# A change to a kernel

A Trainium2 kernel in raw Bass. Each change is traced through the code before it is run; then its result is given, and at the end why.

## The inputs

From the reference program:

~~~python
kernel_name = 'mk_seq_postln_d1_jaxref_r4_a7640d'
_drawn_inputs = setup_inputs
def setup_inputs(seed: int=0):
    np.random.seed(seed)
    _w = jnp.asarray
    def _L0_attn_setup():
        import jax, jax.numpy as jnp
        import numpy as np
        B, S, D, H = (2, 512, 512, 16)
        HD = D // H
        key = jax.random.key(seed)
        kx, kq, kk, kv, ko = jax.random.split(key, 5)
        scale = 1.0 / np.sqrt(D)
        return {'x': jax.random.normal(kx, (B, S, D), dtype=jnp.float32), 'wq': jax.random.normal(kq, (D, D), dtype=jnp.float32) * scale, 'wk': jax.random.normal(kk, (D, D), dtype=jnp.float32) * scale, 'wv': jax.random.normal(kv, (D, D), dtype=jnp.float32) * scale, 'wo': jax.random.normal(ko, (D, D), dtype=jnp.float32) * scale}
    _L0_attn_in = _L0_attn_setup()
    def _L0_ffn_setup():
        import jax, jax.numpy as jnp
        import numpy as np
        RANK = 64
        SCALING = 1.0 / RANK
        TEMPERATURE = 1.0
        key = jax.random.key(seed)
        k_x, k_a, k_b, k_w = jax.random.split(key, 4)
        B_, S, D = (4, 512, 512)
        E, R, O = (8, RANK, 512)
        x = jax.random.normal(k_x, (B_, S, D), dtype=jnp.float32)
        A = jax.random.normal(k_a, (E, R, D), dtype=jnp.float32) * (1.0 / np.sqrt(D))
        Bw = jax.random.normal(k_b, (E, O, R), dtype=jnp.float32) * 0.02
        Wr = jax.random.normal(k_w, (E, D), dtype=jnp.float32) * (1.0 / np.sqrt(D))
        br = jnp.zeros((E,), dtype=jnp.float32)
        return {'x': x, 'A': A, 'B': Bw, 'Wr': Wr, 'br': br}
    _L0_ffn_in = _L0_ffn_setup()
    _d = {'L0_attn_x': _L0_attn_in['x'], 'L0_attn_wq': _L0_attn_in['wq'], 'L0_attn_wk': _L0_attn_in['wk'], 'L0_attn_wv': _L0_attn_in['wv'], 'L0_attn_wo': _L0_attn_in['wo'], 'L0_ffn_A': _L0_ffn_in['A'], 'L0_ffn_B': _L0_ffn_in['B'], 'L0_ffn_Wr': _L0_ffn_in['Wr'], 'L0_ffn_br': _L0_ffn_in['br']}
    _x0 = _d['L0_attn_x']
    _d['L0_attn_x'] = jax.random.normal(jax.random.fold_in(jax.random.key(seed), 1), (4, 1024, 512), dtype=_x0.dtype)
    del _x0
    return _d
def setup_inputs(seed=0):
    import zlib
    import numpy as np
    out = dict(_drawn_inputs(seed))
    spreads = {'L0_ffn_br': (0.0, 0.8)}
    factors = {'L0_ffn_A': 8.0, 'L0_ffn_B': 8.0, 'L0_ffn_Wr': 8.0}
    for name, (base, spread) in spreads.items():
        noise = np.random.default_rng([zlib.crc32(name.encode()), seed]).standard_normal(out[name].shape)
        drawn = base * np.exp(spread * noise) if base else spread * noise
        out[name] = jnp.asarray(drawn.astype(out[name].dtype))
    for name, factor in factors.items():
        out[name] = (out[name] * factor).astype(out[name].dtype)
    return out
~~~

## The kernel

This version passes the check below. Parts that the changes do not touch are left out, as marked.

~~~python
from contextlib import ExitStack
import concourse.bass as bass
from concourse import mybir
def build_attention_lora_moe_block(nc, xT, x, wqT, wkT, wvT, woT, aT, bT, wrT, br, out):
    f32, f32r = mybir.dt.float32, mybir.dt.float32r
    ALU, ACT, AX = mybir.AluOpType, mybir.ActivationFunctionType, mybir.AxisListType
    D, TOK = xT.shape
    B, S, _ = x.shape
    E = br.shape[1]
    R = aT.shape[1] // E
    HD = 32
    H = D // HD
    KT = D // 128
    KB = S // 128
    PAIRS = H // 2
    QUADS = H // 4
    UNITS = 2 * KB
    HALVES = 2 * UNITS
    SLOTS = B * PAIRS
    LAST = SLOTS - 1
# ... lines 21 to 30 left out
    PASSES = 3
# ... lines 32 to 38 left out
    def last_of(load):
        return 2 * load + 1 if load < 2 * SLICES else load + 16
# ... lines 41 to 47 left out
    def qks(b, first, n):
        return [("qk", 16 * b + first + m) for m in range(n)]
    def tiles(kind, b, first, n):
        return [(kind, KB * b + first + m) for m in range(n)]
    def expert_pieces(b, fill):
# ... lines 53 to 56 left out
        at = KB * b
        pieces = take(0, 0) + [("t1", at)] + take(0, 1) + [("lg", at)] + take(1, 0) + [("h", at), ("t1", at + 1)]
        for t in range(KB):
            pieces += ([("z", at + t - 1)] if t else []) + [("t2", at + t)]
            pieces += ([("lg", at + t + 1)] if t + 1 < KB else []) + take(t + 2, 0)
            pieces += ([("h", at + t + 1)] if t + 1 < KB else []) + take(t + 2, 1) + ([("t1", at + t + 2)] if t + 2 < KB else [])
        return pieces + fill + [("z", at + KB - 1)]
    def spread(pieces, rooms):
        size = [cost(kind) * CHUNKS[kind] for kind, _ in pieces]
        total, spent, out, n = sum(size), 0, [], 0
        for room in range(len(rooms)):
            out.append([])
            until = total * sum(rooms[:room + 1]) / sum(rooms)
            while n < len(pieces) and (room + 1 == len(rooms) or spent + size[n] / 2 <= until):
                out[-1].append(pieces[n])
                spent += size[n]
                n += 1
        return out
    PLAN, FROM, TO = {}, {}, {}
    for batch in range(B):
        at, final = PAIRS * batch, batch + 1 == B
        if batch == 0:
            for n in range(3):
                PLAN[at + n] = qks(0, 4 + 4 * n, 4)
            TO[at] = 24
            PLAN[at + 3], FROM[at + 3] = qks(1, 0, 1), 18
            for n in range(3):
                PLAN[at + 4 + n] = qks(1, 1 + 4 * n, 4)
            PLAN[at + 7] = qks(1, 13, 3) + tiles("v", 1, 0, 1)
        else:
            whole = 1 if batch == 1 else 4
            outputs = tiles("o", batch - 1, 0, KB)
            first = 0 if batch == 1 else 2
            PLAN[at] = tiles("v", batch, whole, KB - whole) + outputs[:first]
            PLAN[at + 1] = outputs[first:6 + first]
            fill = qks(batch + 1, 0, 14) if not final else []
# ... lines 93 to 99 stand in the diff
    FIRST_MAXES = [2 * KB * i + 2 * qb for i in range(2) for qb in range(KB // 2)]
    FIRST_MAXES += [m for m in range(MAXES) if m not in FIRST_MAXES]
    AT, ENDS = {}, {}
    ORDER = [piece for piece in OPENING if piece[0] != "max_t"]
    def apart(chunks):
        for chunk in [chunk for chunk in chunks if chunk[0] == "lg"]:
            middle = ("h", chunk[1], PASSES * KT // 2)
            if middle in chunks:
                chunks.remove(chunk)
                chunks.insert(chunks.index(middle), chunk)
        return chunks
    for s in range(SLOTS):
        chunks = apart([(kind, n, c) for kind, n in PLAN[s] for c in range(CHUNKS[kind])])
        begin, end, spent, total = FROM.get(s, 0), TO.get(s, HALVES), 0, sum(cost(kind) for kind, _, _ in chunks)
        for kind, n, c in chunks:
            half = HALVES * s + begin + int((end - begin) * (spent + cost(kind) / 2) / total)
            AT.setdefault(half, []).append((kind, n, c))
            if c + 1 == CHUNKS[kind]:
                ENDS.setdefault(half, []).append((kind, n))
            spent += cost(kind)
        ORDER += [piece for piece in PLAN[s] if piece[0] not in SHORT]
    LOAD_X, X_HIGH, X_PASS, X_LOW, KEEP_X, AGAIN_X = {}, {}, {}, {}, {}, {}
    for batch in range(1, B):
        for turn in range(2):
            c = turn if batch == 1 else 1 - turn
            if batch == 1:
                load, first, step = HALVES * 3 + (1, 9)[c], HALVES * 3 + 10 + 7 * c, 1
            elif turn == 0:
# ... lines 128 to 144 stand in the diff
        s, h = divmod(half, HALVES)
        if s < 2:
            late = 5 * s
            until = MAXES * (s + 1) + min(MAXES, max(0, MAXES * (h + 1 - late) // (MAX_AT - late)))
            if s and h >= MAX_AT:
                until += 2 * (h + 1 - MAX_AT)
        else:
            until = half + 1 + MAXES + 2 * LEAD
        ITEMS[half] = range(made, max(made, min(until, MAXES * SLOTS)))
        made = ITEMS[half].stop
# ... lines 155 to 166 stand in the diff
    def next_turn(what):
        TURN[what], FREES[what] = len(TURNS), frees + (what[0] not in SHORT)
        TURNS.append(what)
        return FREES[what]
    for g in range(MAXES):
        frees = next_turn(("max", g))
    frees = next_turn(("max_t", 0))
    for half in range(HALVES * SLOTS):
        s, h = divmod(half, HALVES)
        for g in ITEMS[half]:
            frees = next_turn(("max", g))
        if h == MAX_AT and s < LAST:
            frees = next_turn(("max_t", s + 1))
        if s and h == den_at(s):
            frees = next_turn(("den", s - 1))
        if half in X_PASS:
            batch, turn, kt = X_PASS[half]
            frees = next_turn(("xi", 2 * KT * batch + KT * turn + kt))
        for kind, n, _ in AT.get(half, ()):
            if kind in SHORT:
                frees = next_turn((kind, n))
    FIRST = KB * (B - 1)
    CLOSING = [("part", KB - 2), ("den", LAST), ("part", KB - 1)] + [("o", FIRST + t) for t in range(5)]
    CLOSING += [("t1", FIRST), ("o", FIRST + 5), ("lg", FIRST), ("o", FIRST + 6), ("h", FIRST), ("t1", FIRST + 1), ("o", FIRST + 7)]
    CLOSING += [("lg", FIRST + 1)]
    for t in range(KB):
        CLOSING.append(("t2", FIRST + t))
        if t + 1 < KB:
            CLOSING.append(("h", FIRST + t + 1))
        if t + 2 < KB:
            CLOSING.append(("t1", FIRST + t + 2))
# ... lines 198 to 200 left out
    NORM, NORMS = {}, []
    for batch in range(B):
        for kind in ("o", "z"):
            for t in range(0, KB, 2):
                alone = (batch, kind, t) == (B - 1, "z", KB - 2)
                for group in ([(t, 1), (t + 1, 1)] if alone else [(t, 2)]):
                    NORMS.append(group)
                    for m in range(group[1]):
                        NORM[kind, KB * batch + group[0] + m] = len(NORMS) - 1
# ... lines 210 to 212 left out
    with ctx:
# ... lines 214 to 225 left out
        wv_d, a_d, b_d = (nc.dram_tensor(n, (128, 2, KT, D), f32).ap() for n in ("wv_parts", "a_parts", "b_parts"))
        x_d = nc.dram_tensor("x_parts", (B - 2, 128, 2, KT, 512), f32).ap()
# ... lines 228 to 231 left out
        xT_f, xT_s = twins("xT_s", [128, 2, KT, 512])
# ... lines 233 to 237 left out
        r, r_s = twins("r", [128, KB, D])
# ... lines 239 to 252 left out
        x_loaded, r_loaded = [sem(f"x_loaded{i}") for i in range(2)], sem("r_loaded")
        x_hi, xi_ready, x_lo = sem("x_hi"), sem("xi_ready"), sem("x_lo")
# ... lines 255 to 258 left out
        ab_raw, ab_hi, ab_lo, ab_stored = sem("ab_raw"), sem("ab_hi"), sem("ab_lo"), sem("ab_stored")
        a_loaded, b_loaded = sem("a_loaded"), sem("b_loaded")
        x_kept, x_again = sem("x_kept"), sem("x_again")
# ... lines 262 to 269 left out
        sc_ready, exp_done, pv_done, pv_copied = sem("sc_ready"), sem("exp_done"), sem("pv_done"), sem("pv_copied")
        add_done, last_added, den_done = sem("add_done"), sem("last_added"), sem("den_done")
        den_spread, rec_done, rec_stored, rden_loaded = sem("den_spread"), sem("rec_done"), sem("rec_stored"), sem("rden_loaded")
        norm_done = sem("norm_done")
# ... lines 274 to 280 left out
        FREED_BY = {"qk": lo_done, "v": v_done, "o": o_added, "part": part_added, "h": hm_done, "z": z_added, "t1": yT_done,
                    "t2": hmT_done, "lg": eq_done, "xi": x_lo}
# ... lines 283 to 285 left out
        for turn, piece in enumerate(TURNS):
            BANK[piece] = mx[turn % NMX]
# ... lines 288 to 298 left out
        def sums(s):
            if not second(s):
                return Psum[:, :, :]
            if s < PAIRS:
                return wo_s[:, :, :].rearrange("p (i a) d -> p i (a d)", i=2)
            return wqk_f[:, :, :, :, :].rearrange("p i a k n -> p i (a k n)")
        def raw_slice(j, place):
            g, kind = j // 2, j % 2
            return place[:, KT * kind:KT * kind + KT, 128 * g:128 * g + 128]
        def slice_parts(j):
            if j < 2:
                return [wqk_s[:, j, n, :, :] for n in range(2)]
            return [att_parts[:, 512 * j:512 * j + 512].rearrange("p (k n) -> p k n", n=128), raw_slice(j, r_s)]
        def parts(n):
            return yT if n < 16 and n % 2 else split
        def x_half(b, c):
            return (wb_f, wb) if b < 2 and c else (xT_f, xT_s)
        def res(b):
            return x_tail if b + 1 == B else r[:, :, :]
        def den_half(s):
            return HALVES * (s + 1) + den_at(s + 1)
        def norm_half(s):
            return HALVES * (s + 2) + 4 if s and s % PAIRS == 0 else den_half(s) + 13
        def summed(v):
            p, k = divmod(v, UNITS)
            if p == LAST:
# ... lines 325 to 329 left out
        def _(sp):
            xT_v = xT.rearrange("(k p) t -> p k t", p=128)
            def load_raw(n, part):
                for kind, source in enumerate((wqT, wkT)):
                    sp.dma_start(r[:, KT * kind:KT * kind + KT, part], source.rearrange("(k p) n -> p k n", p=128)[:, :, part]) \
                        .then_inc(raw_loaded[n], 16)
            def store_slice(j):
                sp.wait_ge(slice_lo, j + 1)
                for n, half in enumerate(slice_parts(j)):
                    sp.dma_start(wqk_d[j, :, n, :].rearrange("p (k n) -> p k n", n=128), half.bitcast(f32)).then_inc(slices_stored, 16)
            def load_weights(j):
                sp.wait_ge(slices_stored, 32 * SLICES)
                sp.wait_ge(qk_ready, 4 if j < SLICES + 2 else last_of(j - 2) + 1)
                sp.dma_start(wqk_s[:, j % 2, :, :, :].bitcast(f32).rearrange("p a k n -> p (a k n)"),
                             wqk_d[j % SLICES].rearrange("p a n -> p (a n)")).then_inc(wqk_loaded[j % 2], 16)
            def store_wv():
                sp.wait_ge(wv_lo, KT)
                sp.dma_start(wv_d, wide[:, :, :, :].bitcast(f32)).then_inc(wv_stored, 16)
            def load_wo():
                sp.wait_ge(den_done, PAIRS - 2)
                sp.dma_start(wo_s[:, :, :], woT.rearrange("(k p) n -> p k n", p=128)).then_inc(wo_loaded, 16)
            def store_qk(n):
                b, g, kind, c = piece_of(n)
                hi = (Q_HI, K_HI)[kind]
                sp.wait_ge(lo_done, n + 1)
                sp.dma_start(qk_d[b, hi:hi + 2, 128 * g:128 * g + 128, 512 * c:512 * c + 512].rearrange("l d t -> d l t"),
                             parts(n)[:, :, :].bitcast(f32)).then_inc(qk_stored[n % 2], 16)
            def load_parts(q, i, at, signal):
                b, h = q // PAIRS, 2 * (q % PAIRS) + i
                for n, (k_part, q_part) in enumerate(((K_HI, Q_HI), (K_LO, Q_HI), (K_HI, Q_LO))):
                    sp.dma_start(stack(q, i)[HD * n:HD * n + HD, :, at].bitcast(f32),
                                 qk_d[b, k_part:q_part + 1:q_part - k_part, HD * h:HD * h + HD, at].rearrange("s d t -> d s t")) \
                        .then_inc(signal, 16)
            def load_first(c):
                for stored in qk_stored:
                    sp.wait_ge(stored, 16 * (c + 1))
                for i in range(2):
                    load_parts(0, i, slice(512 * c, 512 * c + 512), (loaded0[0], loaded1[0])[i] if c else first_half[i])
            def load_stack(q, i):
                b, g = q // PAIRS, q % PAIRS // 2
                for stored in qk_stored:
                    sp.wait_ge(stored, 16 * (8 * b + (2 * g + 2 if b < 2 else g + 5)))
                free = q - (3, 2)[i]
                if free >= 0:
                    sp.wait_ge(sc_ready, HALVES * (free + 1))
                load_parts(q, i, slice(0, S), (loaded0[q % 3], loaded1[q % 2])[i])
            def load_max(q):
                sp.wait_ge(mx_done, FREES["max_t", q])
                for i in range(2):
                    for a in range(2):
                        sp.dma_start(stack(q, i)[3 * HD + a:3 * HD + a + 1, 1, :].bitcast(f32).rearrange("a (r t) -> a r t", t=128),
                                     mrow[KB * i:KB * i + KB, a, :].bitcast(f32)).then_inc(m_loaded, 16)
            def spread_den(s):
                sp.wait_ge(mx_done, FREES["den", s])
                if s:
                    sp.wait_ge(rec_done, s)
                for j in range(4):
                    sp.dma_start(spread_s[HD * j:HD * j + HD, :], den_s[HD * j:HD * j + 1, :].rearrange("a (r t) -> a r t", t=16)) \
                        .then_inc(den_spread, 16)
            def store_rec(s):
                sp.wait_ge(rec_done, s + 1)
                sp.dma_start(den_d[s].rearrange("j (r t) -> (j r) t", t=16), spread_s[:, :]).then_inc(rec_stored, 16)
            def load_rden(s):
                sp.wait_ge(rec_stored, 16 * (s + 1))
                for j in range(4):
                    sp.dma_start(den_s[HD * j:HD * j + HD, :], den_d[s, j:j + 1, :].to_broadcast([HD, 512])).then_inc(rden_loaded, 16)
            def store(b, t, n=2):
# ... lines 397 to 402 stand in the diff
            store_qk(1)
            load_first(0)
            store_qk(2)
            store_qk(3)
            load_first(1)
            load_raw(2, slice(256, D))
            for i in range(2):
                load_stack(1, i)
            load_max(0)
            for half in range(HALVES * SLOTS):
                s, h = divmod(half, HALVES)
                b, p = divmod(s, PAIRS)
                if h == 0 and s and s + 1 < SLOTS:
                    load_stack(s + 1, 1)
                for n in ends(half - 2, "qk"):
                    store_qk(n)
                    if n >= 16 and n == last_of(load_of(n)) and load_of(n) + 2 < LOADS:
                        load_weights(load_of(n) + 2)
                for n in ends(half - 14, "z"):
                    if n % 2:
                        store(n // KB, n % KB - 1)
                if h == (14 if s else 28) and s + 2 < SLOTS:
                    sp.wait_ge(sc_ready, half)
                    load_stack(s + 2, 0)
                if half % 8 == 6 and half // 8 < SLICES:
                    store_slice(half // 8)
                if s == 2 and h in (2, 8):
                    load_weights(SLICES + h // 8)
                if s == 2 and h == 18:
                    store_wv()
                if h == 2 and s == PAIRS - 1:
# ... lines 434 to 437 left out
                if h == MAX_AT + 1 and s < LAST:
# ... lines 439 to 441 left out
            sp.wait_ge(out_stored, 64 * B + 16)
        @block.gpsimd
        def _(pool):
# ... lines 445 to 450 left out
            pool.memset(eps_s[:, :], EPS).then_inc(const_ready, 1)
            pool.wait_ge(const_ready, CONSTS)
            pool.wait_ge(x_loaded[1], 16)
            pool.dma_start(wide_f[:, 1, :, :], wvT.rearrange("(k p) n -> p k n", p=128)).then_inc(wv_raw, 16)
            pool.wait_ge(qk_ready, 5)
            pool.dma_start(wr_f[:, :, 1, :], wrT.rearrange("(k p) n -> p k n", p=128)).then_inc(tail_loaded, 16)
            pool.dma_start(br_s[:, :], br.to_broadcast([128, E])).then_inc(tail_loaded, 16)
            def add(s, k):
                unit, i = UNITS * s + k, k % 2
                so_far = ADDS_BEFORE[s] + (k // 2 - 1 if s == LAST else k - 3)
                pool.wait_ge(exp_done, 2 * unit + 2)
                if k < 4:
                    if k == 2:
                        before = [q for q in range(s) if second(q) == second(s)]
                        if before:
                            pool.wait_ge(den_done, before[-1] + 1)
                        if s == PAIRS * (B - 1) + 1:
                            pool.wait_ge(qk_ready, 16 * B)
                    pool.tensor_tensor(sums(s)[:, i, :], P[:, (unit - 2) % NP, :], P[:, unit % NP, :], ALU.add).then_inc(add_done, 1)
                else:
                    pool.wait_ge(add_done, so_far)
                    pool.tensor_tensor(sums(s)[:, i, :], sums(s)[:, i, :], P[:, unit % NP, :], ALU.add).then_inc(add_done, 1)
            def deviation(group):
                first, n = NORMS[group]
                g = slice(first, first + n)
                pool.wait_ge(mv_done, group + 1)
                if group:
                    pool.wait_ge(nmr_done, group)
                pool.tensor_tensor(ve[:, 0:n], mv[:, g, 1], eps_s[:, 0:n], ALU.add).then_inc(dev_step, 1)
                pool.tensor_tensor(nmean[:, 0:n], mv[:, g, 0], mone[:, 0:n], ALU.mult).then_inc(dev_step, 1)
                pool.wait_ge(dev_step, 3 * group + 2)
# ... lines 482 to 492 stand in the diff
                    pool.wait_ge(o_ready, KB * b)
                if b == 0 and p % 2 == 0 and p:
                    pool.wait_ge(slices_stored, 32 * SLICES)
                    pool.wait_ge(qk_ready, 2 * p + 4)
                for c in range(2):
                    if c:
                        pool.wait_ge(norm_done, 2 * s + 1)
                    pool.tensor_tensor(attT[64 * (p % 2):64 * (p % 2) + 64, p // 2, 512 * c:512 * c + 512],
                                       pv_s[64 * c:64 * c + 64, s % 2, :], den_s[64 * c:64 * c + 64, :],
                                       ALU.mult).then_inc(norm_done, 1)
                pool.wait_ge(norm_done, 2 * s + 2)
            def x_low(b, turn, kt):
                pool.wait_ge(x_hi, 2 * KT * b + KT * turn + kt + 1)
                pool.tensor_tensor(xT_s[:, 1, kt, :], xT_f[:, 1, kt, :], xT_s[:, 0, kt, :].bitcast(f32), ALU.subtract).then_inc(x_lo, 1)
# ... lines 507 to 513 stand in the diff
                    for n in ends(half - 2, kind):
                        if n % 2:
                            deviation(NORM[kind, n])
# ... lines 517 to 528 stand in the diff
                for n, place in enumerate(SPLIT_AT.values()):
                    if half in range(place + 4, place + 4 + 4 * KT, 4):
                        ab_low(n, (half - place) // 4 - 1)
            for group in range(NORM["o", FIRST], len(NORMS)):
                deviation(group)
        @block.tensor
        def _(pe):
            def take_turn(what):
                turn = TURN[what]
                if turn >= NMX:
                    old, n = TURNS[turn - NMX]
                    if old in SHORT:
                        pe.wait_ge(FREED_BY[old], n + 1)
                    else:
                        pe.wait_ge(mx_done, FREES[old, n])
                return BANK[what]
            def begin(piece, last):
                if not last and piece[0] in SHORT:
                    return take_turn(piece)
                late = BEFORE["last", piece] if last else BEFORE[piece]
                if late and late[0] == "den":
                    pe.wait_ge(rec_done, LAST + 4)
                elif late:
                    pe.wait_ge(FREED_BY[late[0]], late[1] + 1)
                return BANK["last", piece] if last else BANK[piece]
            def one_of_three(bank, weights, moving, c):
                i, j = ((0, 0), (0, 1), (1, 0))[c % PASSES]
                return pe.matmul(bank, weights[i], moving[j], start=(c == 0), stop=(c == PASSES * KT - 1))
            def qk(n, c, bank):
                kt, (b, g, kind, half) = c // PASSES, piece_of(n)
                x_parts = x_half(b, half)[1]
                if c % PASSES == 0 and (b == 0 or kt == 0):
                    turn = half if b < 2 else 1 - half
                    pe.wait_ge(x_lo, 2 * KT * b + KT * turn + (KT if b else kt + 1))
# ... lines 563 to 574 left out
            def v(n, c, bank):
                kt, (b, kb) = c // PASSES, divmod(n, KB)
                half, at = kb // 4, slice(128 * (kb % 4), 128 * (kb % 4) + 128)
                x_parts = x_half(b, half)[1]
                if c == 0:
                    if b > 1 and half:
                        pe.wait_ge(x_again, 16 * (b - 1))
                    else:
                        pe.wait_ge(x_lo, 2 * KT * b + KT * (half + 1 if b < 2 else 2))
# ... lines 584 to 587 left out
                done = one_of_three(bank[:, :], [x_parts[:, i, kt, at] for i in range(2)], [wide[:, i, kt, :] for i in range(2)], c)
                if c == PASSES * KT - 1:
                    done.then_inc(v_ready, 1)
            def o(n, kt, bank, only=False):
# ... lines 592 to 594 left out
                if t == 0:
                    pe.wait_ge(norm_done, 2 * PAIRS * (n // KB + 1))
# ... lines 597 to 623 left out
            def h(n, c, bank):
                kt, at = c // PASSES, slice(128 * (c // PASSES), 128 * (c // PASSES) + 128)
# ... lines 626 to 628 left out
                done = one_of_three(bank[:, :], [yT[:, i, at] for i in range(2)], [wide[:, i, kt, :] for i in range(2)], c)
# ... lines 630 to 636 left out
            def z(n, c, bank):
                kt, at = c // PASSES, slice(128 * (c // PASSES), 128 * (c // PASSES) + 128)
# ... lines 639 to 641 left out
                done = one_of_three(bank[:, :], [hmT[:, i, at] for i in range(2)], [wb[:, i, kt, :] for i in range(2)], c)
                if c == PASSES * KT - 1:
                    done.then_inc(z_ready, 1)
            def den(s, _, bank=None):
# ... lines 646 to 648 left out
                if s == LAST:
                    pe.wait_ge(last_added, adds(s) // 2)
                for n in range(1 + tail(s)):
                    for c in range(2):
                        for i in range(2):
                            at = HD * (2 * c + i)
                            block = P[:, (UNITS * (s + 1) - 2 + i) % NP, :] if n else sums(s)[:, i, :]
                            done = pe.matmul(bank[at:at + HD, :], ones[:, :], block[:, 512 * c:512 * c + 512],
                                             start=(n == 0), stop=(n == tail(s)))
# ... lines 658 to 662 left out
            def xi(b, c, kt):
                bank = take_turn(("xi", 2 * KT * b + KT * c + kt))
                pe.wait_ge(x_loaded[c], 16 * (b + 1))
# ... lines 666 to 688 left out
            def out_block(s, kb):
                pe.wait_ge(exp_done, 2 * (UNITS * s + 2 * kb + 2))
                if s % PAIRS == 0:
                    pe.wait_ge(v_done, KB * (s // PAIRS) + kb + 1)
                if kb == 0 and s:
                    pe.wait_ge(pv_copied, s)
                for c in range(2):
                    for i in range(2):
                        at, head = HD * (2 * c + i), 2 * (s % PAIRS) + i
                        done = pe.matmul(pv[at:at + HD, :], V[:, kb, HD * head:HD * head + HD],
# ... lines 699 to 713 left out
            for half in range(HALVES * SLOTS):
# ... lines 715 to 719 left out
                if half % HALVES == MAX_AT and s < LAST:
                    max_t(s + 1)
                if s and half % HALVES == den_at(s):
                    den(s - 1, 0)
                if c == 1 and s:
                    for kb in blocks(s - 1, UNITS + k):
                        if kb < KB:
                            out_block(s - 1, kb)
                if c == 1:
                    for kb in blocks(s, k):
                        out_block(s, kb)
                if half in X_PASS:
                    xi(*X_PASS[half])
                for kind, n, chunk in AT.get(half, ()):
                    bank = begin((kind, n), False) if chunk == 0 else BANK[kind, n]
                    KIND[kind](n, chunk, bank)
            for kb in blocks(LAST, UNITS + 1):
                out_block(LAST, kb)
            pe.wait_ge(exp_done, 2 * UNITS * SLOTS)
            pe.wait_ge(mx_done, max(FREES.values()))
            for piece in CLOSING:
                kind, n = piece
                bank = begin(piece, True)
                if kind == "o":
                    o(n, KT - 1, bank, True)
                else:
                    for c in range(CHUNKS[kind]):
                        KIND[kind](n, c, bank)
        @block.scalar
        def _(act):
            for kind, source in enumerate((wqT, wkT)):
                act.dma_start(r[:, KT * kind:KT * kind + KT, 0:128], source.rearrange("(k p) n -> p k n", p=128)[:, :, 0:128]) \
                    .then_inc(raw_loaded[0], 16)
# ... lines 753 to 767 stand in the diff
                act.dma_start(xT_s[:, :, :, :].bitcast(f32), x_d[b - 2]).then_inc(x_again, 16)
            def load_raw_ab(n):
# ... lines 770 to 780 stand in the diff
                    act.wait_ge(v_ready, KB * B)
                elif b:
# ... lines 783 to 793 stand in the diff
                if b == 1:
                    act.wait_ge(qk_ready, 32)
                    act.dma_start(wb[:, :, :, :].bitcast(f32), b_d).then_inc(b_loaded, 16)
            def load_wv(b):
                act.wait_ge(h_ready, KB * (b - 1))
                act.dma_start(wide[:, :, :, :].bitcast(f32), wv_d).then_inc(wv_loaded, 16)
            def x_high(b, turn, kt):
                c = turn if b < 2 else 1 - turn
                plain, rounded = x_half(b, c)
                act.wait_ge(x_loaded[c], 16 * (b + 1))
                act.activation(rounded[:, 0, kt, :], plain[:, 1, kt, :], ACT.Copy).then_inc(x_hi, 1)
            def ab_high(n, kt):
                act.wait_ge(ab_raw, 16 * (n + 1))
                act.activation(r_s[:, kt, :], r[:, KT + kt, :], ACT.Copy).then_inc(ab_hi, 1)
            def slice_high(j):
                act.wait_ge(raw_loaded[min(j // 2, 2)], 32)
                act.activation(slice_parts(j)[0], raw_slice(j, r), ACT.Copy).then_inc(slice_hi, 1)
            def wv_high(kt):
                act.wait_ge(wv_raw, 16)
                act.activation(wide[:, 0, kt, :], wide_f[:, 1, kt, :], ACT.Copy).then_inc(wv_hi, 1)
            def exp(unit, c):
                if c == 0 and unit >= NP:
                    old, k = divmod(unit - NP, UNITS)
                    act.wait_ge(pv_done, (unit - NP) // 2 + 1)
                    if k < adds(old) + 2:
                        act.wait_ge(*summed(unit - NP))
                    else:
                        act.wait_ge(den_done, old + 1)
                act.wait_ge(sc_ready, 2 * unit + c + 1)
                act.activation(P[:, unit % NP, 512 * c:512 * c + 512], sc[c][:, :], ACT.Exp).then_inc(exp_done, 1)
            def hi_part(n):
                act.wait_ge(qk_ready, n + 1)
# ... lines 826 to 831 left out
            def copy_v(n):
                act.wait_ge(v_ready, n + 1)
                if n >= KB:
                    act.wait_ge(pv_done, KB * (PAIRS * (n // KB) - 1) + n % KB + 1)
# ... lines 836 to 865 left out
                               scale=rstd[:, t:t + 1]).then_inc(out_done if kind == "z" else y_done, 1)
            slice_high(0)
            for m in range(KT):
                x_high(0, m // KT, m % KT)
            slice_high(1)
            for m in range(KT, KT + 2):
                x_high(0, m // KT, m % KT)
            hi_part(0)
            for m in range(KT + 2, 2 * KT):
                x_high(0, m // KT, m % KT)
            hi_part(1)
            for kt in range(KT):
                wv_high(kt)
            hi_part(2)
            hi_part(3)
            for n in range(2):
                slice_high(2 + n)
                copy_v(n)
            for n in range(2, 6):
                copy_v(n)
            slice_high(4)
            copy_max(0)
            slice_high(5)
            copy_v(6)
            slice_high(6)
            copy_v(7)
            slice_high(7)
            for half in range(HALVES * SLOTS):
                unit, c = divmod(half, 2)
                s, k = divmod(unit, UNITS)
                exp(unit, c)
# ... lines 897 to 903 stand in the diff
                if h == 1 and p == 1 and b:
                    load_ab(b)
# ... lines 906 to 919 stand in the diff
                    softmax_sum(n)
                if c == 1 and k == 1 and s:
                    copy_out(s - 1)
                for kind, n in ENDS.get(half, ()):
                    if kind == "qk":
                        hi_part(n)
                    elif kind == "v":
                        copy_v(n)
                    elif kind == "t1":
                        copy_yT(n, BANK[kind, n])
                    elif kind == "t2":
                        copy_hmT(n, BANK[kind, n])
                if half in X_HIGH:
                    x_high(*X_HIGH[half])
                if half == WR_AT:
                    act.wait_ge(tail_loaded, 32)
                    act.activation(wr_s[:, :, 0, :], wr_f[:, :, 1, :], ACT.Copy).then_inc(wr_hi, 1)
                for n, place in enumerate(SPLIT_AT.values()):
                    if half in range(place, place + 4 * KT, 4):
                        ab_high(n, (half - place) // 4)
                for kind, late in (("o", 7), ("z", 11)):
                    for m in range(2):
                        for n in ends(half - late + m, kind):
                            if n % 2:
                                layer_norm(kind, n - m)
            copy_out(LAST)
            for kind, n in CLOSING:
                t = n % KB
                if kind == "t1":
                    if t < 4:
                        for m in range(2):
                            layer_norm("o", FIRST + 2 * t + m)
                    copy_yT(n, BANK["last", (kind, n)])
                elif kind == "lg":
                    softmax_sum(n)
                elif kind == "t2":
# ... lines 956 to 962 left out
        def _(dve):
            def max_item(g):
                q, m = divmod(g, MAXES)
                at = m if q else FIRST_MAXES[m]
                dve.wait_ge(mx_ready, g + 1)
                dve.tensor_reduce(mxc[:, q % 2, at:at + 1], BANK["max", g][:, :], AX.X, ALU.max).then_inc(mx_done, 1)
# ... lines 969 to 978 left out
            def x_low(c, kt):
                plain, rounded = x_half(0, c)
                dve.wait_ge(x_hi, KT * c + kt + 1)
                dve.tensor_tensor(rounded[:, 1, kt, :], plain[:, 1, kt, :], rounded[:, 0, kt, :].bitcast(f32), ALU.subtract).then_inc(x_lo, 1)
            def x_low_passed(b, c, kt):
# ... lines 984 to 986 left out
                dve.tensor_tensor(rounded[:, 1, kt, :], BANK["xi", n][:, :], rounded[:, 0, kt, :].bitcast(f32), ALU.subtract).then_inc(x_lo, 1)
# ... lines 988 to 1015 left out
            def last_add(k):
                unit = UNITS * LAST + k
                before = [q for q in range(LAST) if second(q) == second(LAST)]
                dve.wait_ge(exp_done, 2 * unit + 2)
                if k == 3:
                    dve.wait_ge(den_done, before[-1] + 1)
                    dve.tensor_tensor(sums(LAST)[:, 1, :], P[:, (unit - 2) % NP, :], P[:, unit % NP, :], ALU.add).then_inc(last_added, 1)
                else:
                    dve.wait_ge(last_added, k // 2 - 1)
                    dve.tensor_tensor(sums(LAST)[:, 1, :], sums(LAST)[:, 1, :], P[:, unit % NP, :], ALU.add).then_inc(last_added, 1)
            def last_normalise(c, bank):
                p = PAIRS - 1
                if c == 0:
                    dve.wait_ge(den_done, SLOTS)
                    dve.wait_ge(norm_done, 2 * LAST)
                    for n in range(4):
                        dve.reciprocal(den_s[:, 128 * n:128 * n + 128], bank[:, 128 * n:128 * n + 128]).then_inc(rec_done, 1)
                    dve.wait_ge(rec_done, LAST + 4)
                    dve.wait_ge(pv_copied, SLOTS)
                dve.tensor_tensor(attT[64 * (p % 2):64 * (p % 2) + 64, p // 2, 512 * c:512 * c + 512],
                                  pv_s[64 * c:64 * c + 64, LAST % 2, :], den_s[64 * c:64 * c + 64, :], ALU.mult).then_inc(norm_done, 1)
            def statistics(kind, n):
                b, t = divmod(n, KB)
                at = 2 * KB * b + KB * (kind == "z") + t + 1
                dve.bn_stats(stats[:, t, :], res(b)[:, t, :]).then_inc(stats_done, 1)
                first, size = NORMS[NORM[kind, n]]
                if t == first + size - 1:
                    dve.wait_ge(stats_done, at)
# ... lines 1044 to 1130 left out
            for half in range(HALVES * SLOTS):
                s, h = divmod(half, HALVES)
                for kind, n in ENDS.get(half - 1, ()):
                    if kind == "t1":
                        yT_low(n, BANK[kind, n])
                    elif kind == "t2":
# ... lines 1137 to 1139 left out
                if h == MAX_AT and s < LAST:
                    max_lo(s + 1)
                if half in X_LOW and X_LOW[half][0] == 1:
                    x_low_passed(*X_LOW[half])
                for kind, n in ENDS.get(half - 1, ()):
# ... lines 1145 to 1147 left out
                    elif kind == "part":
                        add_part(n, bank)
                    elif kind == "o":
                        add_attention(n, bank)
                    elif kind == "z":
                        add_experts(n, bank)
                    elif kind == "lg":
                        largest_logit(n, bank)
                    elif kind == "h":
# ... lines 1157 to 1163 left out
                if s == LAST and h % 4 == 3 and 3 <= h // 2 < adds(s) + 2:
                    last_add(h // 2)
            for t in ends(HALVES * SLOTS - 1, "part"):
                add_part(t, BANK["part", t])
            for kind, n in CLOSING:
# ... lines 1169 to 1172 left out
                elif kind == "part":
                    add_part(n, bank)
                elif kind == "o":
                    add_attention(n, bank)
                elif kind == "t1":
                    yT_low(n, bank)
                elif kind == "lg":
                    largest_logit(n, bank)
                elif kind == "h":
                    inverse_sum(n)
                    masked(n, bank)
                elif kind == "t2":
                    hmT_low(n, bank)
                elif kind == "z":
# ... lines 1187 to 1212 left out
~~~

## The check

Each version is built for the chip and then run in the instruction-level simulator with its race detector on. The run must end, and the outputs must be finite and agree with the reference within bounds. A version can fail by a data race, a semaphore race, a deadlock, NaN or inf, wrong values, a read of memory that it has not written, or a refusal by the build. The simulator fills memory that was never written with NaN and refuses most reads of bytes that still belong to an earlier tile.

## Change 1, to the kernel above

~~~diff
--- before.py
+++ after.py
@@ -93,7 +93,7 @@
             for n, pieces in enumerate(spread(outputs[6 + first:] + expert_pieces(batch - 1, fill), [1] * 5)):
                 PLAN[at + 2 + n] = pieces
             if not final:
-                TO[at + 7], FROM[at + PAIRS] = 27, 8
+                TO[at + 7], FROM[at + PAIRS] = 24, 6
             PLAN[at + 7] = tiles("part", 0, 0, 6) if final else qks(batch + 1, 14, 2) + tiles("v", batch + 1, 0, 4)
     OPENING = qks(0, 0, 4) + tiles("v", 0, 0, 6) + [("max_t", 0)] + tiles("v", 0, 6, 2)
     EARLY = {("v", n, PASSES * kt + PASSES - 1): 1 + (n > 2) for n in range(1, 6) for kt in range(KT)}
@@ -128,17 +128,17 @@
                 load, first, step = HALVES * (PAIRS * (batch - 1) + 1) + 3, HALVES * (PAIRS * (batch - 1) + 1) + 11, 4
             else:
                 load = 1 + max(half for half, done in ENDS.items() if ("qk", 16 * batch + 7) in done)
-                first, step = load + 6, 2
+                first, step = load + 6, 3
             LOAD_X[load] = batch, c
             for kt in range(KT):
                 place = first + step * kt
                 X_HIGH[place - (batch == 1)] = X_LOW[place + 1] = batch, turn, kt
                 if batch == 1:
                     X_PASS[place] = batch, turn, kt
-            if batch > 1 and turn == 0:
-                KEEP_X[place + 14] = batch
+                elif turn == 0:
+                    KEEP_X[place + 8] = batch, kt
         if batch > 1:
-            AGAIN_X[HALVES * PAIRS * batch - 4] = batch
+            AGAIN_X[HALVES * PAIRS * batch - 7] = batch
     SPLIT_AT, WR_AT = {"a": HALVES * 4, "b": HALVES * 5 + 28}, HALVES * 2 + 20
     ITEMS, made = {}, MAXES
     for half in range(HALVES * SLOTS):
@@ -155,12 +155,12 @@
     def second(s):
         return s % 2 == 1 and (s < PAIRS - 1 or s > PAIRS * (B - 1))
     def tail(s):
-        return s < PAIRS or s == LAST
+        return s < PAIRS or s % PAIRS == PAIRS - 1
     def adds(s):
         return UNITS - 2 - 2 * tail(s)
     ADDS_BEFORE = [sum(adds(q) // (1 + (q == LAST)) for q in range(s)) for s in range(SLOTS + 1)]
     def den_at(s):
-        return 6 if tail(s - 1) or s % PAIRS == 0 else 11 if second(s) != second(s - 1) or s % PAIRS == 2 else 3
+        return 6 if s <= PAIRS or s % PAIRS == 5 else 11 if second(s) != second(s - 1) or s % PAIRS == 2 else 3
     def blocks(s, k):
         return ((k - 5) // 2, (k - 3) // 2) if k % 4 == 1 and k >= 5 else ()
     TURNS, TURN, FREES, frees = [], {}, {}, 0
@@ -397,6 +397,8 @@
                 sp.wait_ge(out_done, KB * b + t + n)
                 sp.dma_start(tokens(out, b, t, n), res(b)[:, t:t + n, :]).then_inc(out_stored, 16)
             for c in range(2):
+                if c:
+                    sp.wait_ge(x_loaded[0], 16)
                 sp.dma_start(x_half(0, c)[0][:, 1, :, :], xT_v[:, :, 512 * c:512 * c + 512]).then_inc(x_loaded[c], 16)
             load_raw(1, slice(128, 256))
             store_qk(0)
@@ -482,11 +484,13 @@
                 pool.tensor_tensor(rstd[:, g], ve[:, 0:n], mhalf[:, 0:n], ALU.pow).then_inc(dev_step, 1)
                 pool.wait_ge(dev_step, 3 * group + 3)
                 pool.tensor_tensor(nmr[:, g], nmean[:, 0:n], rstd[:, g], ALU.mult).then_inc(nmr_done, 1)
-            def normalise(s, added, deviations):
+            def normalise(s, added, deviations, lows):
                 b, p = divmod(s, PAIRS)
                 pool.wait_ge(add_done, added)
                 if deviations:
                     pool.wait_ge(nmr_done, deviations)
+                if lows:
+                    pool.wait_ge(x_lo, lows)
                 pool.wait_ge(rden_loaded, 64 * (s + 1))
                 pool.wait_ge(pv_copied, s + 1)
                 if p == 0 and b:
@@ -507,7 +511,7 @@
             def ab_low(n, kt):
                 pool.wait_ge(ab_hi, KT * n + kt + 1)
                 pool.tensor_tensor(r_s[:, KT + kt, :], r[:, KT + kt, :], r_s[:, kt, :].bitcast(f32), ALU.subtract).then_inc(ab_lo, 1)
-            added = deviations = 0
+            added = deviations = lows = 0
             for half in range(HALVES * SLOTS):
                 s, h = divmod(half, HALVES)
                 for kind in ("o", "z"):
@@ -517,12 +521,14 @@
                             deviations += 1
                 for back in (1, 2):
                     if s >= back and norm_half(s - back) == half:
-                        normalise(s - back, added, deviations)
+                        normalise(s - back, added, deviations, lows)
                 if h % 2 and 2 <= h // 2 < adds(s) + 2 and (s < LAST or h % 4 == 1):
                     add(s, h // 2)
                     added += 1
                 if half in X_LOW and X_LOW[half][0] > 1:
                     x_low(*X_LOW[half])
+                    batch, turn, kt = X_LOW[half]
+                    lows = 2 * KT * batch + KT * turn + kt + 1
                 if half == WR_AT + 1:
                     pool.wait_ge(wr_hi, 1)
                     pool.tensor_tensor(wr_s[:, :, 1, :], wr_f[:, :, 1, :], wr_s[:, :, 0, :].bitcast(f32), ALU.subtract).then_inc(wr_lo, 1)
@@ -753,15 +759,15 @@
             xT_w = xT.rearrange("(k p) t -> p k t", p=128)
             def load_x(b, c):
                 if b > 1 and c == 0:
-                    act.wait_ge(x_kept, 16 * (b - 1))
+                    act.wait_ge(x_kept, 16 * KT * (b - 1))
                     act.wait_ge(qk_ready, 16 * b + 8)
                 elif b:
                     act.wait_ge(qk_ready, 16 * b)
                     act.wait_ge(v_ready, KB * b)
                 act.dma_start(x_half(b, c)[0][:, 1, :, :], xT_w[:, :, S * b + 512 * c:S * b + 512 * c + 512]).then_inc(x_loaded[c], 16)
-            def keep_x(b):
-                act.wait_ge(x_lo, 2 * KT * b + KT)
-                act.dma_start(x_d[b - 2], xT_s[:, :, :, :].bitcast(f32)).then_inc(x_kept, 16)
+            def keep_x(b, kt):
+                act.wait_ge(x_lo, 2 * KT * b + kt + 1)
+                act.dma_start(x_d[b - 2, :, :, kt, :], xT_s[:, :, kt, :].bitcast(f32)).then_inc(x_kept, 16)
             def again_x(b):
                 act.wait_ge(qk_ready, 16 * (b + 1))
                 act.wait_ge(v_ready, KB * b + KB // 2)
@@ -770,11 +776,11 @@
                 act.wait_ge(slices_stored, 32 * SLICES)
                 act.wait_ge(qk_ready, 16)
                 if n:
-                    act.wait_ge(ab_stored, 16)
+                    act.wait_ge(ab_stored, 16 * KT)
                 act.dma_start(r[:, KT:2 * KT, :], (aT, bT)[n].rearrange("(k p) n -> p k n", p=128)).then_inc(ab_raw, 16)
-            def store_ab(n):
-                act.wait_ge(ab_lo, KT * (n + 1))
-                act.dma_start((a_d, b_d)[n].rearrange("p a k d -> p (a k) d"), r_s[:, :, :].bitcast(f32)).then_inc(ab_stored, 16)
+            def store_ab(n, kt):
+                act.wait_ge(ab_lo, KT * n + kt + 1)
+                act.dma_start((a_d, b_d)[n][:, :, kt, :], r_s[:, kt:2 * KT:KT, :].bitcast(f32)).then_inc(ab_stored, 16)
             def load_res(b):
                 if b + 1 == B:
                     act.wait_ge(qk_ready, 16 * B)
@@ -783,11 +789,11 @@
                     act.wait_ge(out_stored, 64 * b)
                 else:
                     act.wait_ge(qk_ready, 16)
-                    act.wait_ge(ab_stored, 32)
+                    act.wait_ge(ab_stored, 32 * KT)
                 act.dma_start(res(b), tokens(x, b, 0, KB)).then_inc(r_loaded, 16)
             def load_ab(b):
                 act.wait_ge(v_ready, KB * (b + 1))
-                act.wait_ge(ab_stored, 32)
+                act.wait_ge(ab_stored, 32 * KT)
                 if b == 1:
                     act.wait_ge(wv_stored, 16)
                 act.dma_start(wide[:, :, :, :].bitcast(f32), a_d).then_inc(a_loaded, 16)
@@ -897,7 +903,7 @@
                 b, p, h = s // PAIRS, s % PAIRS, half % HALVES
                 if half in LOAD_X:
                     load_x(*LOAD_X[half])
-                if h == 6 and p == 0 and b:
+                if h == 12 and p == 0 and b:
                     load_res(b - 1)
                 if h == 2 and p == 1 and b + 1 == B:
                     load_res(b)
@@ -906,14 +912,14 @@
                 if h == 2 and p == 7 and 0 < b < B - 1:
                     load_wv(b + 1)
                 if half in KEEP_X:
-                    keep_x(KEEP_X[half])
+                    keep_x(*KEEP_X[half])
                 if half in AGAIN_X:
                     again_x(AGAIN_X[half])
                 for n, place in enumerate(SPLIT_AT.values()):
                     if half == place - 8:
                         load_raw_ab(n)
-                    if half == place + 38:
-                        store_ab(n)
+                    if half in range(place + 20, place + 20 + 4 * KT, 4):
+                        store_ab(n, (half - place) // 4 - 5)
                 if half % HALVES == MAX_AT and s < LAST:
                     copy_max(s + 1)
                 for n in ends(half - 4, "lg"):
~~~

### Trace

1. Hunks in order.
 - `TO[at + 7], FROM[at + PAIRS] = 24, 6`: moves the q/k and v pieces of slots 15 and 23, and the v and o pieces of slots 16 and 24.
 - Step 3 for the second x half; `KEEP_X` becomes one entry per kt; `AGAIN_X` moves from -4 to -7.
 - `tail` now also holds at slots 15 and 23, which alters `adds`, `ADDS_BEFORE` and the den matmuls; `den_at` changes.
 - SP waits on `x_loaded[0]` before the second x load.
 - `normalise` gains a wait on `x_lo`.
 - `keep_x` and `store_ab` become KT DMAs each; waits on `x_kept` and `ab_stored` are scaled.
 - `load_res` moves from h 6 to h 12; the four stores start at place+20.

 Numbers: B=4, S=1024, KT=4, KB=8, PAIRS=8, UNITS=16, HALVES=32, SLOTS=32, LAST=31.

2. Slot 15: `PLAN[15]` holds 2 qk and 4 v. With equal chunk costs (`cost` is left out) that is 72 chunks in 24 halves. The v tiles end near halves 11, 15, 19, 23. `copy_v` waits `pv_done` for KB*15+kb+1. Do the out blocks come in time? `blocks` gives kb 0,1 at half 11, kb 2,3 at half 19. PE issues `out_block` before the `AT` chunks of that half, and those blocks need exp only through units 3 and 7, halves 7 and 15. A copy that waits a half or two does not stop them.

3. Slot 16: pieces start at half 6. v 4..7 need `pv_done` of blocks 4..7, at slot 15 half 27 and slot 16 half 3. The first output waits `norm_done` 32, met by `normalise(15)`. `den_at(16)` is now 3, so `norm_half(15)` is slot 16 h 16, while four v tiles precede the output on PE, putting it, with equal chunk costs, near half 28. `out_block(16,4)` and `out_block(16,5)` at half 27 want v 4 and 5, which, with equal chunk costs, end near 11 and 17. These orders hold.

4. `AGAIN_X`: slot 15 h 25. `again_x(2)` waits `qk_ready` 48 and `v_ready` 20. The fourth v ends by half 23, since TO is 24, so ACT does not wait for work behind itself. It overwrites both parts of `xT_s`; every PE reader is counted by those two waits, and PE itself waited for `x_lo`. Was x_d fully written? `load_x(2,0)` on the same ACT queue waited `x_kept` 16*KT*1=64 earlier. Yes.

5. `keep_x` for batch 2: load at slot 9 h 3, places h 11, 15, 19, 23; lows at 12..24; keeps at 19, 23, 27, 31. Each waits `x_lo` 16+kt+1, so `xT_s[:, :, kt, :]` has both parts. Source [128,2,512] matches `x_d[b - 2, :, :, kt, :]`. The four DMAs share `x_kept`, and the Trainium skill's DMA page warns that partial counts on a shared semaphore do not name a DMA; here the wait is for all 64, then 128 for batch 3, with batch 3's keeps issued after the first wait. No partial count is used. ACT at half 31 waits for Pool at half 24, and Pool's adds up to there need exp only through half 23, so no cycle.

6. Step 3: the second half's lows end at load+16 instead of load+13, where load is one past the end of qk 16b+7. `qk` with kt==0 waits for all KT of them. Could PE reach qk 16b+8 so early that its stall starves ACT's exp before X_HIGH at load+15? This depends on the `take` lines 53 to 56 and on PE's score lead at lines 715 to 719, which are left out. The old pacing needed load+13, so a sizeable gap exists; three more halves are not shown to break it. This stays open as a deadlock risk.

7. `x_lo` in `normalise`: `lows` is set only after Pool's own x_low of batch ≥2, and equals the count after it. DVE's 16 for batches 0 and 1 precede. Pool waits for its own earlier instruction, so it ends. `x_low` runs in order, so the count is exact.

8. `tail` at slots 15 and 23: `adds` is 12, the last add is k=13 at h 27. den then reads P of units 14 and 15 directly. Is exp of those done when den is at half 3, before `out_block(15,6)` in the same half? If lines 646 to 648 carry no exp wait, the order must come from elsewhere: two score tensors `sc[c]` alternate by half, so scores of half 3 in slot 16 can be written only after exp of half 1 there, and ACT runs exps in order, which covers slot 15. The score wait itself is in left-out lines 666 to 688, but without it `sc` would race in the passing code. For reuse of P, exp takes `den_done` old+1 when k≥14, and den at half 3 is issued before that is needed unless NP is under four.

9. `den_at`: s=13 and 21 go from 3 to 6, 29 from 11 to 6, 16 and 24 from 6 to 3. At s=13 `add(13,2)` at h 5 waits `den_done` 13, from PE half 6; PE reaching half 6 does not need that add. At 29, sums(28) is Psum and sums(29) is wqk_f, so no clash, and den waits on nothing later. den_s sequence: norm(12) slot 13 h 19 before den(13) slot 14 h 3; norm(15) slot 16 h 16 before den(16) slot 17 h 3; norm(16) slot 18 h 4 before den(17) at h 11; norm(28) slot 29 h 19 before den(29) at slot 30 h 11. `TURNS` and `FREES` are built from the same `den_at`, as is PE's loop. DVE's and SP's den placement lines are left out.

10. `store_ab`: place a=128 gives stores at 148, 152, 156, 160; lows were at 132..144. `r_s[:, kt:2 * KT:KT, :]` picks kt and KT+kt, the high and the low part, matching `[:, :, kt, :]`. `load_raw_ab(1)` at 180 waits 64, which needs all four, and the next stores start at 208. `ab_high(1,kt)` waits `ab_raw` 32, behind that load, so it cannot overwrite rows being read. `load_res(0)` and `load_ab` wait 128.

11. `load_res` at h 12: slot 8 for batch 0, whose outputs are planned from slot 9; slot 16 for batch 1, first output, with equal chunk costs, near half 28. The reload waits `out_stored` 64*b, stores issued many slots ahead. SP's new `x_loaded[0]` wait at 16 is met by the DMA just issued; ACT's later increments of it follow `qk_ready` 16, well after.

12. Weighing: the riskiest new access is den(15)'s direct read of P at half 3, ordered through the reuse of `sc` and in-order exps; its overwrite is held by `act.wait_ge(den_done, old + 1)`. What stays open is the slower second x half against hidden `take` spacing, which would be a deadlock if it failed. No fault is established in the printed lines, so a pass is forecast.

Verdict before the run: it passes the check (chance of passing: 77 in 100).

### Result

The version passed the check. It also gave the right result on a Trainium2 chip.

## Why change 1 passed

A near version failed with a data race:

~~~text
RaceCondition: Serialization hazard (Pool instruction with Q7 core 4 writing SBUF partitions 64-79 then Pool instruction with Q7 core 0 writing SBUF partitions 64-79): the earlier instruction is Pool instruction #394 and engine Pool is only synchronized with Pool instructions through #393 when the current instruction issues; two Q7 cores both reading, or both writing, the same 16 SBUF partitions at the same time can corrupt data and hang the Pool engine (seen on trn2 hardware). Make the Pool engine wait for the earlier instruction's completion before it issues the current one.
Earlier instruction:
[cut]
~~~

From that version to this one:

~~~diff
--- before.py
+++ after.py
@@ -485,9 +485,11 @@
                 pool.wait_ge(dev_step, 3 * group + 3)
                 pool.tensor_tensor(nmr[:, g], nmean[:, 0:n], rstd[:, g], ALU.mult).then_inc(nmr_done, 1)
-            def normalise(s, added, deviations):
+            def normalise(s, added, deviations, lows):
                 b, p = divmod(s, PAIRS)
                 pool.wait_ge(add_done, added)
                 if deviations:
                     pool.wait_ge(nmr_done, deviations)
+                if lows:
+                    pool.wait_ge(x_lo, lows)
                 pool.wait_ge(rden_loaded, 64 * (s + 1))
                 pool.wait_ge(pv_copied, s + 1)
@@ -510,5 +512,5 @@
                 pool.wait_ge(ab_hi, KT * n + kt + 1)
                 pool.tensor_tensor(r_s[:, KT + kt, :], r[:, KT + kt, :], r_s[:, kt, :].bitcast(f32), ALU.subtract).then_inc(ab_lo, 1)
-            added = deviations = 0
+            added = deviations = lows = 0
             for half in range(HALVES * SLOTS):
                 s, h = divmod(half, HALVES)
@@ -520,5 +522,5 @@
                 for back in (1, 2):
                     if s >= back and norm_half(s - back) == half:
-                        normalise(s - back, added, deviations)
+                        normalise(s - back, added, deviations, lows)
                 if h % 2 and 2 <= h // 2 < adds(s) + 2 and (s < LAST or h % 4 == 1):
                     add(s, h // 2)
@@ -526,4 +528,6 @@
                 if half in X_LOW and X_LOW[half][0] > 1:
                     x_low(*X_LOW[half])
+                    batch, turn, kt = X_LOW[half]
+                    lows = 2 * KT * batch + KT * turn + kt + 1
                 if half == WR_AT + 1:
                     pool.wait_ge(wr_hi, 1)
~~~

The place that could break most easily is Pool's order between `x_low` and `normalise`. `x_low` writes `xT_s[:, 1, kt, :]` over all 128 partitions, so its core 4 holds partitions 64-79. For odd p, `normalise` writes `attT[64 * (p % 2):64 * (p % 2) + 64, ...]`. Cores are counted from the operand's start partition, so there core 0 holds 64-79. That matches the message's "Q7 core 4" then "Q7 core 0".

The message gives the rule: two Q7 cores both reading or both writing the same 16 partitions at once can corrupt data and hang Pool, and the earlier instruction's completion must be waited for. The GPSIMD page agrees that consecutive Pool instructions are no barrier between cores.

The near version's `normalise` waited for `add_done` and `nmr_done`, not for `x_lo`. So an `x_low` issued just before it was uncovered. Instruction #394 is likely that `x_low`; the message does not name it, and the half where the two meet depends on plan lines left out. The second half's new `step` of 3 moves these subtractions.

`lows = 2 * KT * batch + KT * turn + kt + 1` counts every increment up to the last `x_low` issued, and `pool.wait_ge(x_lo, lows)` makes `normalise` wait for it. In the kernel before the change nothing explicit did this; likely placement kept the pair apart.

The trace in hindsight. The forecast was right, but its reasons missed the real risk. Step 7 handled the deciding line only as a question of whether the wait ends and whether the count is exact; both answers hold, yet what the wait protects, Q7 cores meeting on partitions 64-79, was never raised. Step 12 put the riskiest access at den(15)'s read of P instead.

One detail is false: step 11's stores "issued many slots ahead". `expert_pieces` ends with `("z", at + KB - 1)`, so batch 0's last z ends with slot 14, and `ends(half - 14, "z")` puts its store near slot 15 half 13, less than a slot before `load_res(1)` at slot 16 half 12; the wait still ends.

Step 3's "near half 28" rests on piece costs left out, step 8 on NP and the score wait, and step 6 on `take` and the score lead. The pass settles step 6's open deadlock doubt: the second half ending at load+16 did not hang, in the simulator or on the chip.

To carry over. When a change moves a 128-partition Pool instruction near a Pool instruction whose operands start at partition 64, check that a completion wait stands between them, since the Q7 cores are counted from the start partition. A wait that looks redundant on the same engine may be that ordering.
